# A change to a kernel

A Trainium2 kernel in raw Bass. Each change is traced through the code before it is run; then its result is given, and at the end why.

## The inputs

From the reference program:

~~~python
kernel_name = 'mk_flamingo_gated_d4_seqx_r8_b9ae39'
~~~

The reference program's inputs, by name, type and shape:

~~~text
x: float32 [8, 56, 128]
ctx_1024: float32 [8, 1500, 128]
mask_BxS2_ff1: float32 [8, 1500]
mask_BxS2_bk0: bool [8, 1500]
g_xattn: float32 [4]
g_ffn: float32 [4]
L0_xattn_wq: float32 [128, 128]
L0_xattn_wk: float32 [128, 128]
L0_xattn_wv: float32 [128, 128]
L0_xattn_ln_gamma: float32 [128]
L0_xattn_ln_beta: float32 [128]
L0_xattn_dense_w: float32 [128, 128]
L0_xattn_dense_b: float32 [128]
L0_ffn_w_gate: float32 [512, 128]
L0_ffn_w_up: float32 [512, 128]
L0_ffn_w_down: float32 [128, 512]
L1_xattn_q_w: float32 [128, 128]
L1_xattn_q_b: float32 [128]
L1_xattn_k_w: float32 [128, 128]
L1_xattn_k_b: float32 [128]
L1_xattn_v_w: float32 [128, 128]
L1_xattn_v_b: float32 [128]
L1_xattn_o_w: float32 [128, 128]
L1_xattn_o_b: float32 [128]
L1_ffn_router_w: float32 [16, 128]
L1_ffn_gate_up_w: float32 [16, 128, 256]
L1_ffn_down_w: float32 [16, 128, 128]
L1_ffn_shared_gate_w: float32 [256, 128]
L1_ffn_shared_up_w: float32 [256, 128]
L1_ffn_shared_down_w: float32 [128, 256]
L2_xattn_ln_x_w: float32 [128]
L2_xattn_ln_x_b: float32 [128]
L2_xattn_ln_l_w: float32 [128]
L2_xattn_ln_l_b: float32 [128]
L2_xattn_Wq: float32 [128, 512]
L2_xattn_Wkv: float32 [128, 1024]
L2_xattn_q_scale: float32 [64]
L2_xattn_k_scale: float32 [64]
L2_xattn_Wo: float32 [512, 128]
L2_xattn_ln_o_w: float32 [128]
L2_xattn_ln_o_b: float32 [128]
L2_ffn_w1: float32 [512, 128]
L2_ffn_b1: float32 [512]
L2_ffn_w2: float32 [128, 512]
L2_ffn_b2: float32 [128]
L2_ffn_gamma: float32 [128]
L2_ffn_beta: float32 [128]
L3_xattn_Wv: float32 [128, 128]
L3_xattn_Wk: float32 [128, 128]
L3_xattn_Wq: float32 [128, 128]
L3_xattn_Wo: float32 [128, 128]
L3_xattn_bo: float32 [128]
L3_ffn_gate_w: float32 [8, 128]
L3_ffn_gate_up_w: float32 [8, 1024, 128]
L3_ffn_down_w: float32 [8, 128, 512]
~~~

## The kernel

This version passes the check below. Parts that the changes do not touch are left out, as marked.

~~~python
from contextlib import ExitStack, contextmanager
import numpy as np
import concourse.bass as bass
from concourse import mybir
F32 = mybir.dt.float32
F16 = mybir.dt.float16
BF16 = mybir.dt.bfloat16
U8 = mybir.dt.uint8
ALU = mybir.AluOpType
ACT = mybir.ActivationFunctionType
AX = mybir.AxisListType
D = 128
B = 8
S = 56
N = B * S
NT = 4
TT = N // NT
# ... lines 18 to 21 left out
SP = 64
H16, HD16 = 16, 8
H8, HD8 = 8, 64
I2 = H8 * HD8
FF = 512
# ... lines 27 to 112 left out
class Chain:
    def __init__(self, eng, sem):
        self.eng, self.sem, self.n, self.turns = eng, sem, 0, None
    def step(self, ins):
        ins.then_inc(self.sem, 1)
# ... lines 118 to 120 left out
    def link(self, ins):
        self.step(ins)
# ... lines 123 to 125 left out
        before = self.n
# ... lines 127 to 133 left out
        self.eng, self.sem, self.n = eng, sem, 0
# ... lines 135 to 143 left out
def build(nc, io, out):
    ctx = ExitStack()
    with ctx:
        def sb(name, shape, dt=F32):
            return ctx.enter_context(nc.sbuf_tensor(name, shape, dt))[tuple(slice(0, n) for n in shape)]
        def sem(name):
            return ctx.enter_context(nc.semaphore(name))
# ... lines 151 to 154 left out
        d_att = nc.dram_tensor("d_att", (B, H16, S, HD16), F32).ap()
# ... lines 156 to 239 left out
        y2 = carve([TT, NT, D])
# ... lines 241 to 268 left out
        at0 = carve([S, B, D])
# ... lines 270 to 290 left out
        at[0] = core_end
        clnT_s = [carve([D, 2, CL], F16) for _ in range(2)]
        cln_s = [carve([KP, KT + 1, D]) for _ in range(2)]
        qtT = carve([D, 2, H8, N], F16)
        latT = carve([D, 2, N], F16)
        ctxT = carve([D, H8, N])
        qT2 = ctxT
        sscl = [carve([KP, N]) for _ in range(2)]
        pexp = [carve([KP, N]) for _ in range(2)]
        rnl = carve([S, B, H8])
        at[0] = max(at[0], l1_end)
        m2 = carve([D, H8, D])
        w_kT2 = carve([D, 4, D])
        w_vT2 = carve([D, 4, D])
        w_o2 = carve([D, 4, D])
        w_q2 = carve([D, I2])
        qk_col = carve([D, 2])
        at[0] = core_end
        kst = [carve([D, 4, C], F16) for _ in range(3)]
        v3s = [carve([KP, KT, 192]) for _ in range(2)]
        q3 = arena[:, big_at:big_at + 2 * N].bitcast(F16).rearrange("p (g n) -> p g n", g=4)
        v3c = [arena[0:KP, big2_at + KT * D * p:big2_at + KT * D * p + KT * D].rearrange("p (j d) -> p j d", j=KT) for p in range(2)]
        q_hi = carve([D, N], F16)
        q_lo = carve([D, N], F16)
        qst3 = carve([D, B, 4, 4, S], F16)
        p3 = [carve([KP, 16, S]) for _ in range(2)]
        o3 = carve([D, B, 4, S])
        mx3 = [carve([TT, 2, 4, 3]) for _ in range(2)]
        m3 = carve([TT, 2, 64])
        sm8 = carve([TT, 8, NT, 8])
        wt3 = carve([TT, NT, 8])
        at[0] = core_end
        h3 = [carve([D, 4, N]) for _ in range(2)]
        wh3 = [carve([D, 2, 2 * FF], F16) for _ in range(2)]
        xTh = carve([D, 2, N], F16)
        q_z = wex[0][0:TT, 0:FF].rearrange("p (t d) -> p t d", t=NT)
        q_y = wex[0][0:TT, FF:2 * FF].rearrange("p (t d) -> p t d", t=NT)
        q_xT = wex[1][:, N:2 * N]
        qT0 = arena[:, 28762:28762 + N]
        q_st = wex[1][0:TT, 2 * N:2 * N + 24].rearrange("p (t n) -> p t n", t=NT)
        q_mv = wex[1][0:TT, 2 * N + 24:2 * N + 32].rearrange("p (t n) -> p t n", t=NT)
        q_ve, q_rs, q_nb, q_half = (wex[1][0:TT, 2 * N + 32 + 4 * k:2 * N + 36 + 4 * k] for k in range(4))
        ld_c = [sem(f"context_loaded{i}") for i in range(2)]
        ld_q = sem("queries_loaded")
        q_rows, q_act, q_pe, q_pool = sem("query_norms"), sem("queries_act"), sem("queries_pe"), sem("queries_pool")
        ld_t = [sem(f"turned_context_loaded{i}") for i in range(2)]
        ld_a = [sem(f"first_weights_loaded{i}") for i in range(3)]
        ld_w = sem("weights_loaded")
        a_ready = sem("first_weights_ready")
        st = [sem(f"context_results_stored{i}") for i in range(2)]
        a_full, a_free = sem("act_banks_full"), sem("act_banks_free")
        d_full, d_free = sem("dve_banks_full"), sem("dve_banks_free")
        wsum_in, wsum = sem("weight_sums_ready"), sem("weight_sums_summed")
        w_ready = sem("weights_ready")
        lk_full, lk_taken = sem("later_keys_full"), sem("later_keys_taken")
        lv_full, lv_taken = sem("later_values_full"), sem("later_values_taken")
        l_lo = sem("later_keys_remainders")
        h_used = sem("first_hidden_banks_used")
        ld_x = [sem(f"later_context_loaded{k}") for k in range(4)]
        st_l = [sem(f"later_results_stored{i}") for i in range(SETS)]
        c_var, c_sd = sem("context_variance"), sem("context_deviation")
        l0_var, l0_sd = sem("l0_variance"), sem("l0_deviation")
        l0_kn, l0_kaff = sem("l0_keys_normalised"), sem("l0_keys_affine")
        l0_w, l0_rhs = sem("l0_value_weights"), sem("l0_rhs_ready")
        l0_kp = sem("l0_kprime_ready")
        k_hi_ready, cln_hi = sem("l3_k_hi_ready"), sem("context_hi_ready")
        qt_hi = sem("l2_queries_hi_ready")
        sq_used = sem("l2_squares_used")
        acc_full, acc_used = sem("kv_sums_full"), sem("kv_sums_used")
        rn_sq, rn_sd = sem("l2_key_squares"), sem("l2_key_norms")
        dve_s, pool_s = sem("dve_steps"), sem("pool_steps")
        pe_passed = sem("tensor_waits_passed")
        operand, product = sem("operand_ready"), sem("product_ready")
        to_act, from_act = sem("act_input_ready"), sem("act_output_ready")
        ln_var, ln_rstd = sem("variance_ready"), sem("rstd_ready")
        ctx_done = sem("context_pass_done")
        h_in = [sem(f"hidden_products{m}") for m in range(2)]
# ... lines 368 to 374 stand in the diff
        l1_kq, l1_s, l1_m = sem("l1_key_blocks"), sem("l1_scores"), sem("l1_shifted")
        l1_p, l1_t, l1_pt = sem("l1_probs"), sem("l1_probs_transposed"), sem("l1_probsT_ready")
        l1_o, l1_on, l1_ot = sem("l1_out"), sem("l1_out_normalised"), sem("l1_out_transposed")
        l1_done = sem("l1_pair_done")
        ex_ld = [sem(f"expert_loaded{i}") for i in range(2)]
        ex_ldd = [sem(f"expert_down_loaded{i}") for i in range(2)]
        ex_hi, ex_split = sem("expert_weights_hi_ready"), sem("expert_weights_split")
        ex_gu, ex_act, ex_h = sem("expert_gate_up"), sem("expert_activated"), sem("expert_hidden")
        ex_dn, ex_w, ex_acc = sem("expert_down"), sem("expert_weighted"), sem("expert_added")
        ld_m = sem("layer_weights_loaded")
        st_m = sem("latents_stored")
        l2_ld = [sem(f"l2_loaded{i}") for i in range(2)]
        l2_s, l2_sc, l2_p, l2_pv = sem("l2_sim"), sem("l2_scaled"), sem("l2_probs"), sem("l2_pv_tile")
        l2_m = sem("l2_joined_matrices")
        ld_rn = sem("latent_key_norms_loaded")
        l2_zero = sem("l2_queries_zeroed")
        l2_kn = sem("l2_latent_key_norms")
        l2_acc, l2_den = sem("l2_probs_added"), sem("l2_denominators")
        l2_done = sem("l2_batch_done")
        l3_ld = [[sem(f"l3_keys_loaded{i}_{u}") for u in range(2)] for i in range(3)]
        l3_ldv = [sem(f"l3_values_loaded{i}") for i in range(2)]
        l3_pad = sem("l3_pad_loaded")
        l3_v = sem("l3_values_spread")
        l3_q = sem("l3_queries_ready")
        l3_mx = [sem(f"l3_max_sim{r}") for r in range(2)]
        l3_mxd = sem("l3_max_done")
        l3_dg, l3_sh, l3_row = sem("l3_maxima_ready"), sem("l3_maxima_turned"), sem("l3_shift_rows_ready")
        l3_s0 = sem("l3_sim_upper_heads")
        l3_s, l3_p, l3_pv, l3_o = sem("l3_sim"), sem("l3_probs"), sem("l3_pv_tile"), sem("l3_out_copied")
        l3_done = sem("l3_attention_done")
        st_out = sem("out_stored")
        lat_ready, l3_free, out_ready = sem("latents_ready"), sem("l2_memory_free"), sem("out_ready")
        def query_masks(eng, b, src):
            eng.tensor_tensor(qst3[:, b:b + 1].rearrange("p o g h q -> p (o g) h q"),
                              src.unsqueeze(2).broadcast_to([D, 4, 4, S]),
                              gm4.unsqueeze(1).unsqueeze(3).broadcast_to([D, 4, 4, S]), ALU.mult).then_inc(l3_q, 1)
        block = ctx.enter_context(nc.Block())
        def batch(t, b):
            names = "abcd"[:len(t.shape) - 2]
            return t[bass.ds(b, 1)].rearrange("o p " + " ".join(names) + " -> (o p) " + " ".join(names))
        k3_in = d_k3.rearrange("n g e (d s) c -> n (g e d) s c", s=2)
        def later_context(u):
            at = 500 * ((u - 12) % 3)
            return wex[(u - 12) // 3][:, at:at + 500] if u < 18 else arena[:, SQK_AT + 500 * (u - 18):][:, 0:500]
        def keys_taken(u):
            return (a_free, 3 + a_uses(u) + 7) if u < B else (lk_taken, u - B + 1)
        def values_taken(u):
            return (a_free, 3 + a_uses(u) + 8) if u < B else (lv_taken, u - B + 1)
        @block.sync
        def _(sp):
            def load_context(b, p):
                src = io["ctx"][bass.ds(b, 1)].rearrange("o (p j) d -> (o p) j d", j=KT)
                sp.dma_start(c_in[p][0:112], src[0:112]).then_inc(ld_c[p], 16)
                sp.dma_start(c_in[p][112:KP], src[112:KP]).then_inc(ld_c[p], 16)
            def load_turned(b, p):
                sp.dma_start(cT[p].rearrange("p j n -> p (j n)"), batch(io["ctxT"], b)).then_inc(ld_t[p], 16)
            n_first = 4
            first = [[(ident, io["cst"][:, 0:D]),
                      (vec[:, 0:n_first, :], io["vec"][0:n_first].unsqueeze(0).broadcast_to([D, n_first, D]))],
                     [(w_k3, io["L3_wkT"]), (w_l0[:, 0, :], io["L0_wk"]), (w_l0[:, 1, :], io["L0_wv"])],
                     [(w_v3, io["L3_wvT"]), (em, io["mask"].rearrange("b (p j) -> p b j", j=KT)), (w_k2, io["L2_wk"])]]
            for k, loads in enumerate(first):
                for dst, src in loads:
                    sp.dma_start(dst, src).then_inc(ld_a[k], 16)
                if k == 0:
                    sp.dma_start(x, io["x"].rearrange("(t p) d -> p t d", p=TT)).then_inc(ld_q, 16)
                    load_turned(0, 0)
                    sp.dma_start(w_q0, io["L0_wq"]).then_inc(ld_q, 16)
                    load_context(0, 0)
            load_context(1, 1)
            load_turned(1, 1)
            rest = [(wraw, io["wquant"]), (cst[:, D:CST_N], io["cst"][:, D:CST_N]),
                    (vec[:, n_first:, :], io["vec"][n_first:].unsqueeze(0)
                     .broadcast_to([D, len(V128) - n_first, D])),
                    (sel, io["sel"]), (kmask, io["kmask"].rearrange("b (p j) -> p b j", j=KT)),
                    (w_d0, io["L0_wd"]), (w_r3, io["L3_router"]), (w_q3, io["L3_wqT"]),
                    (w_o3, io["L3_woT"]), (qks, io["qks"].unsqueeze(0).broadcast_to([D, 2, HD8])),
                    (b1v, io["b1"].unsqueeze(0).broadcast_to([D, FF])),
                    (gates, io["gates"].unsqueeze(0).broadcast_to([D, 8]))]
            def store_results(b, p, more=True):
                sp.wait_ge(d_free, 6 * b + 3 + 3)
                sp.dma_start(batch(d_cln, b), cln[p].rearrange("p j d -> p (j d)")).then_inc(st[p], 16)
                if more:
                    sp.wait_ge(a_full, a_uses(b) + 8)
                    load_turned(b + 2, p)
                    sp.wait_ge(l0_rhs, b + 1)
                    load_context(b + 2, p)
                if b == B - 1:
                    store_later(b)
                    sp.wait_ge(ctx_done, 1)
                    sp.dma_start(c56T, io["c56T"]).then_inc(l1_ld, 16)
                sp.wait_ge(d_free, 6 * b + 3 + 6)
                sp.dma_start(batch(d_clnT, b), clnT[p]).then_inc(st[p], 16)
                if b < B - 1:
                    store_later(b)
            def load_later(u):
                b, third = UNITS[u]
                sp.dma_start(later_context(u), io["ctxT"][b][:, 500 * third:500 * third + 500]).then_inc(ld_x[(u - 12) // 3], 16)
            def store_later(u):
                (b, third), h = UNITS[u], u % SETS
                sp.wait_ge(l_lo, u + 1)
                sp.dma_start(k3_in[b, :, :, 500 * third:500 * third + 500], late_k3[h]).then_inc(st_l[h], 16)
                sp.wait_ge(*values_taken(u))
                sp.dma_start(batch(d_v3, b)[:, 4 * D * third:4 * D * third + 4 * D], late_v[h]).then_inc(st_l[h], 16)
            portions = {1: rest[0:1], 2: rest[1:2], 3: rest[2:5], 4: rest[5:9], 5: rest[9:12]}
            for b in range(B):
                store_results(b, b % 2, more=b + 2 < B)
                for dst, src in portions.get(b, ()):
                    sp.dma_start(dst, src).then_inc(ld_w, 16)
                if b >= 2:
                    load_later(10 + b)
                if b == 6:
                    for dst, name in ((w_l1, "L1_w"), (w_col1, "L1_cols"), (w_r1, "L1_router")):
# ... lines 488 to 499 stand in the diff
            for u in range(18, 24):
                load_later(u)
            for u in range(13, 24):
                store_later(u)
                if u == 14:
                    sp.wait_ge(lv_full, 14 - B + 1)
                    load_experts1(0, 0)
                if u == 17:
                    sp.wait_ge(lv_full, 17 - B + 1)
                    load_experts1(1, 1)
            sp.wait_ge(lv_full, 23 - B + 1)
            for dst, name in ((w_kT2, "L2_wkT"), (w_vT2, "L2_wvT"), (w_o2, "L2_wo"), (w_q2, "L2_wq"),
                              (qk_col, "qk_cols")):
                sp.dma_start(dst, io[name]).then_inc(ld_m, 16)
            with sp.Fori(0, E1 // G1 // 2 - 1) as i:
                for p in range(2):
                    g = 2 * i + p
                    sp.wait_ge(ex_dn, G1 * (g + 1))
                    load_experts1(g + 2, p)
            sp.wait_ge(lat_ready, 1)
            sp.dma_start(d_lat.rearrange("(t p) d -> p t d", p=TT), y).then_inc(st_m, 16)
            sp.wait_ge(lat_ready, 2)
            sp.dma_start(d_latT, latT).then_inc(st_m, 16)
            sp.wait_ge(st_m, 32)
            def load_keys2(b, p):
                sp.dma_start(clnT_s[p][:, :, 0:C], batch(d_clnT, b)).then_inc(l2_ld[p], 16)
                sp.dma_start(clnT_s[p][:, :, C:CL], d_latT[:, :, bass.ds(b * S, S)]).then_inc(l2_ld[p], 16)
                src = batch(d_cln, b).rearrange("p (j d) -> p j d", j=KT)
                sp.dma_start(cln_s[p][0:112, 0:KT, 0:D], src[0:112]).then_inc(l2_ld[p], 16)
                sp.dma_start(cln_s[p][112:KP, 0:KT, 0:D], src[112:KP]).then_inc(l2_ld[p], 16)
                sp.dma_start(cln_s[p][0:S, KT, 0:D], d_lat[bass.ds(b * S, S), :]).then_inc(l2_ld[p], 16)
            for p in range(2):
                sp.wait_ge(st[p], 32 * (B // 2 + 1))
            for h in range(SETS):
                sp.wait_ge(st_l[h], 32 * 24 // SETS)
            for b in range(2):
                load_keys2(b, b)
            sp.wait_ge(l2_kn, 1)
            sp.dma_start(d_rl.rearrange("(t p) h -> p t h", p=TT), qss[:, 1, :].rearrange("p (t h) -> p t h", t=NT))\
                .then_inc(st_m, 16)
            sp.wait_ge(st_m, 48)
            sp.dma_start(rnl, d_rl.rearrange("(b q) h -> q b h", b=B)).then_inc(ld_rn, 16)
            with sp.Fori(0, B // 2 - 1) as i:
                for p in range(2):
                    b = 2 * i + p
                    sp.wait_ge(l2_pv, (KT + 1) * (b + 1) + 2)
                    load_keys2(b + 2, p)
            def load_keys3(b, p, part):
                cols = (slice(0, 500), slice(500, C))[part]
                src = d_k3[b].rearrange("g e (d s) c -> e s d g c", s=2)
                both = d_k3[b].rearrange("g e r c -> e r g c")
                for hh in range(4):
                    sp.dma_start(kst[p][32 * hh + 8:32 * hh + 24, :, cols], both[hh, :, :, cols]).then_inc(l3_ld[p][part], 16)
                    sp.dma_start(kst[p][32 * hh + 24:32 * hh + 32, :, cols], src[hh, 0, :, :, cols])\
                        .then_inc(l3_ld[p][part], 16)
            def load_values3(b, p):
                src = batch(d_v3, b).rearrange("p (j d) -> p j d", j=KT)
                sp.dma_start(v3c[p][0:112], src[0:112]).then_inc(l3_ldv[p], 16)
                sp.dma_start(v3c[p][112:KP], src[112:KP]).then_inc(l3_ldv[p], 16)
            sp.wait_ge(l3_free, 1)
            for p in range(3):
                for hh in range(4):
                    sp.dma_start(kst[p][32 * hh:32 * hh + 8],
                                 io["pad"][hh % 2]).then_inc(l3_pad, 16)
            for b in range(3):
                for part in range(2):
                    load_keys3(b, b, part)
            sp.wait_ge(l3_free, 2)
            for b in range(2):
                load_values3(b, b)
            for b in range(B - 2):
                if b + 3 < B:
                    sp.wait_ge(l3_s0, KT * b + 4)
                    sp.wait_ge(l3_s, KT * b + 4)
                    load_keys3(b + 3, b % 3, 0)
                sp.wait_ge(l3_v, b + 1)
                load_values3(b + 2, b % 2)
# ... lines 577 to 598 left out
        def _(pe):
# ... lines 600 to 661 left out
                    mm = pe.matmul(ps[0:D, 6 + p, 0:D + 2], kpr[:, j, :], rhs0[:, j, :],
                                   start=(j == 0), stop=(j == KT - 1))
                mm.then_inc(acc_full, 1)
            def l2_keys(turn, p, first_use, tiles=range(KT), bank=0):
                pe.wait_ge(d_free, 6 * turn + 3)
                for j in tiles:
                    k = bank + bank_a(turn, first_use + j)
                    for n, (a, w) in enumerate(((0, 0), (0, 1), (1, 0))):
                        mm = pe.matmul(ps[0:KP, k, :], clnT[p][:, a, KP * j:KP * j + KP], w_k2h[:, w, :],
                                       start=(n == 0), stop=(n == 2))
                    mm.then_inc(a_full, 1)
            def context(b, p, loads, first=False):
                pe.wait_ge(ld_t[p], 16 * loads)
                if first:
                    pe.wait_ge(a_ready, 1)
                for u in range(3):
                    k = bank_d(b, u)
                    for j in range(4):
                        mm = pe.matmul(ps[0:KP, k, D * j:D * j + D], cT[p][:, 4 * u + j, :], w_c,
                                       start=True, stop=True)
                    mm.then_inc(d_full, 1)
                if first:
                    query_rows()
                    pe.wait_ge(ld_a[1], 16 * A_LOADS[1])
                if first:
                    pe.wait_ge(a_ready, 2)
                for u in range(6):
                    k = bank_a(b, u)
                    for j in range(2):
                        mm = pe.matmul(ps[0:KP, k, 256 * j:256 * j + 256], cT[p][:, 2 * u + j, :],
                                       w_l0[:, :, :].rearrange("p a n -> p (a n)"), start=True, stop=True)
                    mm.then_inc(a_full, 1)
                if first:
                    pe.wait_ge(ld_a[2], 16 * A_LOADS[2])
                later_keys(cT[p][:, 0:4, :], bank_a(b, 6)).then_inc(a_full, 1)
                later_values(cT[p][:, 0:4, :], bank_a(b, 7)).then_inc(a_full, 1)
                if not first:
                    l0_sums(b - 1, 1 - p)
                if first:
                    query_columns()
                    pe.wait_ge(a_ready, 3)
                else:
                    l2_keys(b, 1 - p, 8, range(KT // 2))
                pe.wait_ge(d_free, 6 * b + 3 + 3)
                for u in range(3):
                    k = bank_d(b, 3 + u)
                    for j in range(4):
                        mm = pe.transpose(ps[0:D, k, KP * j:KP * j + KP], cln[p][:, 4 * u + j, :],
                                          ident[0:KP, 0:KP])
                    mm.then_inc(d_full, 1)
                if not first and b < B - 1:
                    l2_keys(b, 1 - p, 8, range(KT // 2, KT))
            context(0, 0, 1, first=True)
            for b in range(1, B):
                context(b, b % 2, b // 2 + 1)
            l0_sums(B - 1, 1)
            op.next()
            for b in range(B):
                mm = pe.transpose(ps[0:D, b // 4, D * (b % 4):D * (b % 4) + D], kv_all[:, b, 0:D], ident)
            mm.then_inc(product, 1)
            op.next()
            for b in range(B):
                mm = pe.matmul(ps[0:D, 2 + b // 4, D * (b % 4):D * (b % 4) + D], kvt[:, b, :], w_l0[:, 1, :],
                               start=True, stop=True)
            mm.then_inc(product, 1)
            pe.wait_ge(wsum_in, 2)
            pe.matmul(ps[0:D, 5, 0:5], cs("mean"), mw, start=True, stop=True).then_inc(wsum, 1)
            pe.wait_ge(acc_used, B + 2)
            later(8)
            for b in range(B):
                if b in (0, 3):
                    pe.wait_ge(l0_kv, 1 + b // 3)
                mm = pe.matmul(ps[0:S, 2 + b // 3, 144 * (b % 3):144 * (b % 3) + 144], qT0[:, S * b:S * b + S], kvs[:, b, :],
                               start=True, stop=True)
                if b in (2, 5, 7):
                    mm.then_inc(l0_num, 1)
            pe.wait_ge(l1_ld, L1_LOADS * 16)
            pe.matmul(ps[0:D, 1, 0:N], w_l1[:, 1, :], c56T, start=True, stop=True).then_inc(l1_kv, 1)
# ... lines 740 to 749 stand in the diff
            l2_keys(B, 1, 0, range(KT // 2, KT), bank=3)
            def head_parity(w, r):
                return w.rearrange("p (h r d) -> p r h d", r=2, d=HD16)[:, r]
            for r in range(2):
                pe.matmul(ps[SP * r:SP * r + S, 2, :], cs("mean", 1)[:, 0:S],
                          head_parity(vec[0:1, V128.index("L1_vb"), :], r).unsqueeze(1).broadcast_to([1, B, 8, HD16]),
                          start=True, stop=False, skip_group_check=True)
            for b in range(B):
                for r in range(2):
                    mm = pe.matmul(ps[SP * r:SP * r + S, 2, 64 * b:64 * b + 64], c56T[:, S * b:S * b + S],
                                   head_parity(w_l1[:, 2, :], r), start=False, stop=True, skip_group_check=True)
                    if b == B - 1:
                        mm.then_inc(l1_kv, 1)
            def quantised_ffn(n, first, n_first, second):
                op.next()
                zps = ps[0:D, 0, 0:256].bitcast(BF16)
                for t in range(NT):
                    mm = pe.transpose(zps[:, TT * t:TT * t + TT], zq[:, t, :], ident_h[0:TT, 0:TT])
                mm.then_inc(product, 1)
                op.next()
                for t in range(NT):
                    if n == 0 and t == NT - 1:
                        pe.wait_ge(h_used, 1)
                    for m in range(n_first):
                        pe.matmul(ps[0:TT, h_bank(n, t, m), :], zqT[:, TT * t:TT * t + TT], wquant[:, first + m, :],
                                  start=True, stop=True).then_inc(h_in[m], 1)
                if n == 0:
                    later(13, 14)
                else:
                    keep_clock(26, 7)
                def turn_hidden(t):
                    pe.wait_ge(h_rows, NT * n + t + 1)
                    hps = ps[0:D, 4 + t % 2, 0:256].bitcast(BF16)
                    for c in range(4):
                        mm = pe.transpose(hps[:, TT * c:TT * c + TT], hq[:, t, D * c:D * c + D],
                                          ident_h[0:TT, 0:TT])
                    mm.then_inc(h_turned, 1)
                turn_hidden(0)
                for t in range(NT):
                    if t + 1 < NT:
                        turn_hidden(t + 1)
                    pe.wait_ge(h_cols, NT * n + t + 1)
                    for c in range(4):
                        mm = pe.matmul(ps[0:TT, 2, D * t:D * t + D], hqT[:, c, TT * t:TT * t + TT],
                                       wquant[:, second, D * c:D * c + D], start=(c == 0), stop=(c == 3))
                mm.then_inc(product, 1)
            later(10, 11, 12)
            pe.wait_ge(w_ready, 1)
            pe.wait_ge(l1_ak, 3)
            pe.wait_ge(a_free, a_uses(B) + 3 + KT)
            quantised_ffn(0, 0, 2, 2)
            later(15, 16, 17, 18)
            op.next()
            transposes(z, 0)
            op.next()
            pe.matmul(ps[0:D, 1, 0:N], w_l1[:, 0, :], xT, start=True, stop=True).then_inc(product, 1)
            op.next()
            pe.matmul(ps[0:D, 2, 0:N], cs("rot"), q1T[:, 0:N], start=True, stop=True).then_inc(product, 1)
            later(19)
            op.next()
            def scores1(i):
                pe.wait_ge(l1_kq, i + 1)
                if i:
                    pe.wait_ge(l1_sr, i)
                for e in range(2):
                    at = (2 * i + e) * S
                    for half in range(2):
                        mm = pe.matmul(ps[64 * e:64 * e + 64, half, :], q1T[:, at:at + 64],
                                       kblk[i % 2][:, e, 8 * half:8 * half + 8, :].rearrange("p h s -> p (h s)"),
                                       start=True, stop=True)
                mm.then_inc(l1_s, 1)
            def turn_probs1(i):
                pe.wait_ge(l1_p, i + 1)
                for h in range(8):
                    mm = pe.transpose(ps[0:D, 2 + 2 * (i % 2) + h // 4, D * (h % 4):D * (h % 4) + D],
                                      pr1[i % 2][:, 2 * h:2 * h + 2, :].rearrange("p r s -> p (r s)"), ident)
                mm.then_inc(l1_t, 1)
            def out1(i):
# ... lines 828 to 923 left out
            def sim2(b, p, t):
# ... lines 925 to 928 left out
                for n, (a, q) in enumerate(((0, 0), (0, 1), (1, 0))):
# ... lines 930 to 1009 left out
            def sim3(b, t):
# ... lines 1011 to 1013 left out
                for g in range(4):
                    for r in range(2):
                        rows = slice(64 * r, 64 * r + 64)
# ... lines 1017 to 1061 left out
            for k, names in enumerate((("numA", "numB"), ("denA", "denB"))):
                parts = [(cs(names[0])[:, D * h:D * h + D], o3[:, :, h, :]) for h in range(3)]
                parts += [(cs(names[1]), o3[:, :, 3, :])]
                for n, (w, o) in enumerate(parts):
# ... lines 1066 to 1077 left out
            def gate_up3(e, p, c):
                for m in range(2):
                    at = FF * m + D * c
                    for n, (a, w) in enumerate(((0, 0), (1, 0), (0, 1))):
# ... lines 1082 to 1107 left out
        def _(act):
# ... lines 1109 to 1136 left out
            def context(b, p, loads, first=False, more=True):
                if first:
                    act.wait_ge(ld_q, 32)
                    act.wait_ge(q_rows, 1)
                    for t in range(NT):
                        ins = act.activation(q_z[:, t, :], x[:, t, :], ACT.Identity, bias=q_nb[:, t:t + 1],
                                             scale=q_rs[:, t:t + 1])
                    ins.then_inc(q_act, 1)
# ... lines 1145 to 1147 left out
                if first:
                    act.wait_ge(q_rows, 2)
                    for t in range(NT):
                        ins = act.activation(q_y[:, t, :], ps[0:TT, 7, D * t:D * t + D], ACT.Identity,
                                             bias=q_nb[:, t:t + 1], scale=q_rs[:, t:t + 1])
                    ins.then_inc(q_act, 1)
# ... lines 1154 to 1183 left out
            for ms in (range(0, 3), range(3, 5)):
                for m in ms:
                    ins = act.activation(arena[:, FF * (m % 3):FF * (m % 3) + FF], wraw[:, m, :], ACT.Abs,
                                         accum_out=mw[:, m:m + 1])
                ins.then_inc(wsum_in, 1)
# ... lines 1189 to 1196 left out
            for r in range(2):
                act.wait_ge(l1_kv, 3 + r)
                rows = slice(SP * r, SP * r + S)
# ... lines 1200 to 1287 left out
            def shift_rows3(b):
                act.wait_ge(l3_sh, b + 1)
                for r, heads in ((0, slice(0, 2)), (64, slice(2, 4))):
# ... lines 1291 to 1334 left out
        def _(pool):
# ... lines 1336 to 1390 left out
            def key_blocks(i):
                for e in range(2):
                    at = (2 * i + e) * S
                    ins = pool.tensor_tensor(kblk[i % 2][:, e, :, 0:S], k1T[:, at:at + S].unsqueeze(1)
                                             .broadcast_to([D, 16, S]), cs("hmask").unsqueeze(2)
                                             .broadcast_to([D, 16, S]), ALU.mult)
                    if e == 0:
                        ch.link(ins)
                ins.then_inc(l1_kq, 1)
# ... lines 1400 to 1412 left out
            def add_expert(e, p):
                pool.wait_ge(ex_w, e + 3)
                pool.tensor_tensor(y2, y2, big[:, :, D * p:D * p + D], ALU.add).then_inc(ex_acc, 1)
            rsqrt()
            ch.link(pool.memset(y2, 0.0))
# ... lines 1418 to 1422 left out
            with pool.Fori(0, B // 2) as i:
                for p in range(2):
                    b = 2 * i + p
                    for t in range(KT + 1):
# ... lines 1427 to 1429 left out
                        if t == 0:
                            pool.wait_ge(l2_den, b + 1)
                            ins = pool.tensor_tensor(psum2[p], pexp[(t + p) % 2],
                                                     cs("mean", KP)[:, 0:1].broadcast_to([KP, N]), ALU.mult)
                        else:
                            pool.wait_ge(l2_acc, n + 2)
                            ins = pool.tensor_tensor(psum2[p][0:rows], psum2[p][0:rows], pexp[(t + p) % 2][0:rows],
                                                     ALU.add)
                        ins.then_inc(l2_acc, 1)
# ... lines 1439 to 1465 left out
            ch.link(pool.memset(y2, 0.0))
# ... lines 1467 to 1470 left out
        def _(dve):
# ... lines 1472 to 1560 left out
            def rounded_weights(some):
                ch.sync()
                ch.step(dve.tensor_scalar(wraw[:, some], wraw[:, some], MAGIC, -1.0, ALU.subtract, ALU.max))
            def quantised_weights(some):
                ch.sync()
                dve.tensor_scalar(wquant[:, some], wraw[:, some], 1.0, None, ALU.min).then_inc(w_ready, 1)
# ... lines 1567 to 1618 left out
            def context(b, p, loads, first=False, more=True):
# ... lines 1620 to 1623 left out
                for j in range(KT):
                    if j % 4 == 0:
                        dve.wait_ge(d_full, 6 * b + j // 4 + 1)
                    ins = dve.scalar_tensor_tensor(cln[p][:, j, :], ps[0:KP, 3 + j // 4, D * (j % 4):D * (j % 4) + D],
                                                   sm[:, 6, j:j + 1], spread("L2_xb", KP, 1)[:, 0, :],
                                                   ALU.mult, ALU.add)
                    if j % 4 == 3:
                        ins.then_inc(d_free, 1)
# ... lines 1632 to 1641 left out
                for half in range(1 if more else 2):
                    n_units = 6 if more else 3
                    dve.wait_ge(a_free, a_uses(b) + 3 + n_units * (half + 1))
                    some = slice(2 * n_units * half, 2 * n_units * (half + 1))
                    ch.step(dve.tensor_reduce(sm[:, 10, :].rearrange("p (j a) -> p j a", a=2)[:, some], sq0[:, some],
                                              AX.X, ALU.add))
                ch.sync()
                dve.tensor_scalar(sm[:, 7, :], sm[:, 10, :], 1.0 / D, 1e-6, ALU.mult, ALU.add)\
                    .then_inc(l0_var, 1)
                if first:
                    key_weights()
                else:
                    l0_take(b - 1, 1 - p)
                dve.wait_ge(l0_sd, b + 1)
                ch.link(dve.reciprocal(sm[:, 9, :], sm[:, 8, :]))
                r = sm[:, 9, :].rearrange("p (j a) -> p j a", a=2)
                tt(sm[:, 11, 0:n], r[:, :, 1], em2[:, b, :], ALU.mult)\
                    .then_inc(l0_w, 1)
                tt(kn, kraw, r[:, :, 0:1].broadcast_to([KP, KT, D]), ALU.mult).then_inc(l0_kn, 1)
                if not more:
                    dve.wait_ge(l0_kn, b + 2)
                    ch.link(tt(kn, kn, spread("L0_g", KP, KT), ALU.mult))
                    ch.link(tt(kn, kn, spread("L0_b", KP, KT), ALU.add))
                    dve.tensor_scalar(kpr, kn, 0.0, 1e-6, ALU.max, ALU.add).then_inc(l0_kp, 1)
                if not first:
                    l2_norms(b, 8, range(KT // 2))
                turned_remainders(b, p, range(3 if more else 1))
                if not first and more:
                    l2_norms(b, 8, range(KT // 2, KT))
            def turned_remainders(b, p, units):
                for u in units:
                    dve.wait_ge(cln_hi, 3 * b + u + 1)
                    tt(clnT[p][:, 1, 500 * u:500 * u + 500], ps[0:D, 3 + u, 0:500],
                       clnT[p][:, 0, 500 * u:500 * u + 500], ALU.subtract).then_inc(d_free, 1)
            def query_norm(src, eps):
                for t in range(NT):
                    ch.step(dve.bn_stats(q_st[:, t, :], src(t)))
                ch.sync()
                for t in range(NT):
                    ch.step(dve.bn_aggr(q_mv[:, t, :], q_st[:, t, :]))
                ch.sync()
                dve.tensor_scalar(q_ve, q_mv[:, :, 1], eps, None, ALU.add).then_inc(ln_var, 1)
                rstd_in.next()
                dve.scalar_tensor_tensor(q_nb, q_mv[:, :, 0], -1.0, q_rs, ALU.mult, ALU.mult).then_inc(q_rows, 1)
            ch.link(dve.memset(q_half, -0.5))
            dve.wait_ge(ld_q, 32)
            query_norm(lambda t: x[:, t, :], 1e-5)
            statistics(0, 0, 1)
            l0_weights()
            context(0, 0, 1, first=True)
            for b in range(1, B):
                context(b, b % 2, b // 2 + 1, more=b < B - 1)
            l0_take(B - 1, 1)
            dve.wait_ge(acc_used, B + 2)
            dve.nop().then_inc(ctx_done, 1)
            dve.nop().then_inc(operand, 1)
            turned_remainders(B - 1, 1, range(1, 3))
            ch.link(dve.memset(nhalf, -0.5))
            product_in.next()
            dve.tensor_copy(kvt.rearrange("p b n -> p (b n)"), ps[0:D, 0:2, :].rearrange("p k n -> p (k n)"))\
                .then_inc(operand, 1)
            dve.wait_ge(l0_blk, 1)
            ch.step(tt(ktmp, cs("blk").unsqueeze(1).broadcast_to([D, B, D]),
                       kv_all[:, :, D + 1:D + 2].broadcast_to([D, B, D]), ALU.mult))
            ch.step(tt(kvs[:, :, D:D + 16], cs("hmask").unsqueeze(1).broadcast_to([D, B, 16]),
                       kv_all[:, :, D:D + 1].broadcast_to([D, B, 16]), ALU.mult))
            ch.sync()
            product_in.next()
            for k in range(2):
                some = slice(4 * k, 4 * k + 4)
                ch.link(tt(kvs[:, some, 0:D], ps[0:D, 2 + k, :].rearrange("p (b n) -> p b n", b=4),
                           w_q0.unsqueeze(1).broadcast_to([D, 4, D]), ALU.mult))
                tt(kvs[:, some, 0:D], kvs[:, some, 0:D], ktmp[:, some], ALU.add).then_inc(l0_kv, 1)
            weight_scales()
            for m in range(3):
                scaled_weights(m)
            rounded_weights(slice(0, 3))
            for k in range(3):
                n = 3 if k < 2 else 2
                dve.wait_ge(l0_num, k + 1)
                src = ps[0:S, 2 + k, 0:144 * n].rearrange("p (b n) -> p b n", n=144)
                r = rd0[:, 3 * k:3 * k + n]
                ch.link(dve.tensor_scalar(r, src[:, :, D:D + 16], 1e-6, None, ALU.add))
                ch.link(dve.reciprocal(r, r))
# ... lines 1726 to 1732 stand in the diff
            ch.link(tt(k1T, k1T, cs("cosk"), ALU.mult))
            tt(k1T, k1T, xT3, ALU.add).then_inc(l1_k, 1)
            ch.step(dve.memset(q1T[:, N:N + 8], 0.0))
            small_weights()
            l2_norms(B - 1, 8, range(KT // 2, KT))
            l2_norms(B, 0, range(KT // 2))
            turned(xT2, 2)
            key_biases()
            product_in.next()
            ch.link(tt(y, ps[0:TT, 0, :].rearrange("p (t n) -> p t n", t=NT), spread("L0_db"), ALU.add))
            layernorm(y, y, 1e-6, "L0_g", "L0_b")
            act_in.next()
            residual(0, y)
            for p in range(2):
                dve.wait_ge(st[p], 32 * (B // 2 + 1))
            layernorm(x, z, 1e-5)
            quantise(z, y, zq, ((2, 0), (3, 1)))
            product_in.next()
            dve.tensor_copy(zqT, ps[0:D, 0, 0:256].bitcast(BF16)[:, 0:N]).then_inc(operand, 1)
            l2_norms(B, 0, range(KT // 2, KT))
            dve.wait_ge(sq_used, KT * B + SQ)
            rn_flat = rn[:, :, :, :].rearrange("p b t h -> p (b t h)")
            dve.tensor_scalar(rn_flat, rn_flat, 1e-24, None, ALU.max).then_inc(rn_sq, 1)
            for t in range(NT):
                dve.wait_ge(h_in[1], t + 1)
                act_in.next()
                ch.link(dve.scalar_tensor_tensor(big2[:, t, :], ps[0:TT, h_bank(0, t, 1), :], acol[:, 3, t:t + 1],
                                                 big[:, t, :], ALU.mult, ALU.mult))
                if t == 0:
                    dve.nop().then_inc(h_used, 1)
                ch.step(dve.tensor_reduce(acol[:, 0, t:t + 1], big2[:, t, :], AX.X, ALU.max,
                                          apply_absolute_value=True))
            ch.sync()
            def down(scale_row, bias=None):
                product_in.next()
                for t in range(NT):
                    src = ps[0:TT, 2, D * t:D * t + D]
                    if bias:
                        ch.step(dve.scalar_tensor_tensor(y[:, t, :], src, acol[:, scale_row, t:t + 1],
                                                         spread(bias)[:, t, :], ALU.mult, ALU.add))
                    else:
                        ch.step(dve.tensor_scalar(y[:, t, :], src, acol[:, scale_row, t:t + 1], None, ALU.mult))
                ch.sync()
            quantise(big2, big3, hq, ((4, 2),), ffn=0)
            down(4)
            residual(4, y)
            layernorm(x, z, 1e-5)
            signal(operand)
            turned(xT, 0)
            product_in.next()
            q1 = q1T[:, 0:N]
            dve.tensor_scalar(q1, ps[0:D, 1, 0:N], w_col1[:, 0:1], None, ALU.add).then_inc(operand, 1)
            product_in.next()
            ch.step(tt(xT3, ps[0:D, 2, 0:N], cs("sinq"), ALU.mult))
            ch.link(tt(q1, q1, cs("cosq"), ALU.mult))
            tt(q1, q1, xT3, ALU.add).then_inc(operand, 1)
            def shift1(i):
                sc = sc1[i % 2]
                dve.wait_ge(l1_s, i + 1)
                if i > 1:
                    dve.wait_ge(l1_p, i - 1)
                tt(sc.rearrange("p (k h) s -> p k h s", k=2), ps[:, 0:2, :]
                   .rearrange("p k (h s) -> p k h s", h=8),
                   cs("causal").unsqueeze(1).unsqueeze(1).broadcast_to([D, 2, 8, SP]), ALU.add).then_inc(l1_sr, 1)
                dve.wait_ge(l1_sr, i + 1)
                ch.link(dve.tensor_reduce(m1[:, 0, :], sc, AX.X, ALU.max))
                tt(sc, sc, over(m1[:, 0, :], [D, 16, SP]), ALU.subtract).then_inc(l1_m, 1)
            def normalise1(i):
                dve.wait_ge(l1_o, i + 1)
                if i:
                    dve.wait_ge(l1_ot, i)
                outs = ps[:, 6, 0:8 * 36].rearrange("p (h e r n) -> p e h r n", h=8, e=2, r=2)
                for e in range(2):
                    rows = slice(64 * e, 64 * e + 64)
                    ch.step(dve.reciprocal(m1[rows, 1, :].rearrange("p (h r) -> p h r", r=2), outs[rows, e, :, :, HD16]))
                ch.sync()
                for e in range(2):
                    rows = slice(64 * e, 64 * e + 64)
                    r1 = m1[rows, 1, :].rearrange("p (h r) -> p h r", r=2)
                    ins = tt(o1[rows].rearrange("p (h r d) -> p h r d", h=8, r=2), outs[rows, e, :, :, 0:HD16],
                             r1.unsqueeze(3).broadcast_to([64, 8, 2, HD16]), ALU.mult)
                    if e == 0:
                        ch.step(ins)
                ins.then_inc(l1_on, 1)
# ... lines 1817 to 1853 left out
            def weigh_last(k, e, weight, first):
                dve.wait_ge(ex_acc, first + e + 2)
                residual(k, y2)
# ... lines 1857 to 1940 left out
            def batch2(b, p, first=False):
                for t in range(KT + 1):
# ... lines 1943 to 1947 left out
                    if first and t == 6:
                        rounded_weights(slice(3, 5))
                    if first and t == 8:
                        quantised_weights(slice(3, 5))
# ... lines 1952 to 2055 left out
def kernel(**inputs):
# ... lines 2057 to 2067 left out
    io = {
# ... lines 2069 to 2085 left out
        "L3_wvT": a["L3_xattn_Wv"].T.reshape(D, H16, HD16)[:, SLOT_HEAD].reshape(D, D),
# ... lines 2087 to 2119 left out
~~~

## The check

Each version is built for the chip and then run in the instruction-level simulator with its race detector on. The run must end, and the outputs must be finite and agree with the reference within bounds. A version can fail by a data race, a semaphore race, a deadlock, NaN or inf, wrong values, a read of memory that it has not written, or a refusal by the build. The simulator fills memory that was never written with NaN and refuses most reads of bytes that still belong to an earlier tile.

## Change 1, to the kernel above

~~~diff
--- before.py
+++ after.py
@@ -368,7 +368,8 @@
         h_rows, h_turned, h_cols = sem("hidden_tile_ready"), sem("hidden_tile_turned"), sem("hidden_tile_copied")
         l0_att = sem("l0_attention_ready")
         l0_blk, l0_kv, l0_num = sem("l0_block_weights"), sem("l0_joined_sums"), sem("l0_numerators")
-        l0_st, l0_ld = sem("l0_attention_stored"), sem("l0_attention_loaded")
+        l0_st = [sem(f"l0_attention_stored{k}") for k in range(3)]
+        l0_ld = sem("l0_attention_loaded")
         l1_ld, l1_zero = sem("l1_loaded"), sem("l1_padding_set")
         l1_kv, l1_ak = sem("l1_keys_values_products"), sem("l1_keys_values_copied")
         l1_k, l1_sr = sem("l1_keys_ready"), sem("l1_scores_read")
@@ -488,12 +489,16 @@
                         sp.dma_start(dst, io[name]).then_inc(l1_ld, 16)
             def load_experts1(g, p):
                 sp.dma_start(wex[p][:, 0:G1 * 3 * D], batch(io["L1_ex"], g)).then_inc(ex_ld[p], 16)
-            sp.wait_ge(l0_att, 1)
-            sp.dma_start(d_att.rearrange("b h n e -> n (b h) e"), at0.rearrange("n b (h e) -> n (b h) e", h=H16))\
-                .then_inc(l0_st, 16)
-            sp.wait_ge(l0_st, 16)
-            sp.dma_start(y2, d_att.rearrange("b h n e -> (b h n e)").rearrange("(t p d) -> p t d", p=TT, d=D))\
-                .then_inc(l0_ld, 16)
+            for k in range(3):
+                some = slice(3 * k, min(3 * k + 3, B))
+                sp.wait_ge(l0_att, k + 1)
+                sp.dma_start(d_att[some].rearrange("b h n e -> n (b h) e"),
+                             at0[:, some].rearrange("n b (h e) -> n (b h) e", h=H16)).then_inc(l0_st[k], 16)
+            att_rows = d_att.rearrange("b h n e -> (b h n e)").rearrange("(t p d) -> p t d", p=TT, d=D)
+            for k, some in enumerate((slice(0, 3), slice(3, NT))):
+                for st_k in (l0_st[0:2], l0_st[2:3])[k]:
+                    sp.wait_ge(st_k, 16)
+                sp.dma_start(y2[:, some], att_rows[:, some]).then_inc(l0_ld, 16)
             for u in range(8, 13):
                 store_later(u)
             sp.wait_ge(rn_sq, 1)
@@ -740,10 +745,10 @@
             pe.wait_ge(l1_ak, 1)
             pe.matmul(ps[0:D, 0, 0:N], cs("rot"), k1T, start=True, stop=True).then_inc(l1_kv, 1)
             later(9)
-            pe.wait_ge(l0_att, 1)
+            pe.wait_ge(l0_att, 3)
             l2_keys(B - 1, 0, 8, range(KT // 2, KT), bank=3)
             l2_keys(B, 1, 0, range(KT // 2), bank=3)
-            pe.wait_ge(l0_ld, 16)
+            pe.wait_ge(l0_ld, 32)
             transposes(y2, 2)
             op.next()
             by_tokens(xT2, w_d0[:, :], 0)
@@ -1726,7 +1731,7 @@
                 ins = tt(at0[:, 3 * k:3 * k + n].rearrange("p b (h e) -> p b h e", e=8),
                          src[:, :, 0:D].rearrange("p b (h e) -> p b h e", e=8),
                          r.unsqueeze(3).broadcast_to([S, n, 16, 8]), ALU.mult)
-            ins.then_inc(l0_att, 1)
+                ins.then_inc(l0_att, 1)
             quantised_weights(slice(0, 3))
             dve.wait_ge(l1_kv, 2)
             ch.step(tt(xT3, ps[0:D, 0, 0:N], cs("sink"), ALU.mult))
~~~

### Trace

1. Hunks in order. (a) `l0_st` becomes a list of three semaphores and `l0_ld` stays single. (b) On the sync queue, one store of `at0` into `d_att` becomes three stores of 3, 3 and 2 batches, and one load of `y2` becomes two loads of tiles 0 to 2 and tile 3. (c) On PE, the wait on `l0_att` goes from 1 to 3 and the wait on `l0_ld` from 16 to 32. (d) On DVE, the increment of `l0_att` moves into the loop over k.

2. Names and semaphore count. `l0_st[0:2]`, `l0_st[2:3]` and `l0_st[k]` are all list uses, and the removed lines are the only printed scalar uses. The comprehension variable in `build` is local. Totalling the printed `sem(...)` calls gives about 145 semaphores before the change, and two more are added. The Trainium skill gives 256 per NeuronCore, of which some are reserved.

3. DVE loop. k = 0: n = 3, `dve.wait_ge(l0_num, 1)`, `r = rd0[:, 0:3]`, bank 2, writes `at0[:, 0:3]`, `l0_att` becomes 1. k = 1: bank 3, `at0[:, 3:6]`, value 2. k = 2: n = 2, bank 4, `at0[:, 6:8]`, value 3. Each tt comes after a linked `reciprocal` and carries its own increment, so value k+1 means that the writes of batches 3k to 3k+n-1 have completed. The tt previously had no increment for k = 0 and 1, so no second update is stacked on it in the printed line.

4. Does each store read only finished columns? SP trip k = 0: `some` = 0:3, waits for `l0_att` 1. k = 1: 3:6, waits for 2. k = 2: slice(6, min(9, 8)) = 6:8, waits for 3. These slices match the DVE slices of step 3 exactly. Store 0 can run while DVE writes batches 3 to 5, but per partition these are elements 0 to 383 against 384 to 767, so no bytes are shared.

5. Shapes. `at0` is [56, 8, 128], and its slice rearranges to [56, 48, 8]. Merging b and h needs 16·8 = 128, the batch step, which holds. On the DRAM side `d_att[0:3]` has steps 7168 for b and 448 for h; 16·448 = 7168, so the merge holds and the shape is [56, 48, 8]. The last trip gives [56, 32, 8] on both sides. The partition stays in dim 0 of the SBUF pattern, as the skill's SBUF page demands. With 56 partitions k is 14 engines, hence 4·48 = 192 short runs per engine, far under 65,535.

6. Which batches does each load need? `att_rows` splits 57344 elements as t·14336 + p·128 + d. One batch is 16·56·8 = 7168 elements, so tile t holds batches 2t and 2t+1. Tiles 0 to 2 cover elements 0 to 43007, which is batches 0 to 5; these belong to stores 0 and 1. Tile 3 is elements 43008 to 57343, batches 6 and 7, store 2 only. A split at tile 2 would have been harmless too, but a first load of four tiles would not; the code takes three.

7. Are the loads ordered behind those stores? The first trip loops over `l0_st[0:2]` and waits for 16 on each before the load; the second waits for 16 on `l0_st[2]`. The skill's DMA page says that a shared queue does not order a read behind a write and that only the full 16 means all data has landed. Each in-flight store has its own semaphore, so one store's early engine increments cannot meet another's wait. That is the hazard of a shared count, and three separate names remove it.

8. Load 0 may be in flight while store 2 still writes `d_att`. The store's lowest element is 6·7168 = 43008 and the load's highest is 43007. The ranges touch without overlapping, so there is no DRAM race even if extents are compared as plain intervals.

9. The two loads share `l0_ld`. Could the wait be met early? The total possible is 16 + 16 = 32, and PE waits for `l0_ld` 32 before `transposes(y2, 2)`. Both loads must be complete for that value, so sharing is sound here. The destinations `y2[:, 0:3]` and `y2[:, 3:4]` are disjoint and together fill all four tiles.

10. Does load 0 now overwrite something too soon? Formerly the load followed completion of the whole store. Now it can begin with store 2 still reading `at0[:, 6:8]`. `y2` and `at0` are separate carves; `y2` also serves the later `pool.memset(y2, 0.0)` phases. The `at[0]` moves in lines 242 to 267 are left out, so a shared address cannot be wholly excluded, but nothing printed puts the two in the same place. As for DVE work, SP has passed `wait_ge(l0_att, 3)` before either load, the same point as the old count of 1, so earlier owners of `y2` are as far along as before.

11. PE's PSUM guard. `pe.wait_ge(l0_att, 3)` precedes `l2_keys(..., bank=3)`, which may write banks that DVE reads in trips 1 and 2. Leaving 1 would have let PE write under DVE's read of banks 3 and 4, a same-bank collision; 3 restores the old meaning. The matmuls between the last `l0_num` and this wait write bank 1 and bank 0, and `later(9)` is unchanged.

12. Reuse of `at0`. Anything ordered after PE's `l0_ld` 32 is behind load 1, which is behind `l0_st[2]`, while load 0 is behind stores 0 and 1. So 32 still implies that all three stores have finished reading `at0`.

13. Deadlock? DVE's three trips need only `l0_num` 1, 2 and 3, which PE gives in one run before its wait on `l0_att`. SP's waits follow DVE alone and then its own DMAs. No printed path has DVE waiting on a `y2` load before trip 2, so there is no new cycle.

14. Other readers of `l0_att` in the omitted lines of ACT or POOL, if any, cannot be seen; a wait for 1 there would now pass two trips early. The printed users are all updated.

15. Weighing. No printed line yields a fault. The riskiest new access is load 0 of `d_att` while store 2 is in flight. It is closed by `for st_k in (l0_st[0:2], l0_st[2:3])[k]` together with the tile boundary at element 43008. The remaining risk is an unseen wait on `l0_att` or an unseen address overlap. The forecast is that the version passes.

Verdict before the run: it passes the check (chance of passing: 92 in 100).

### Result

The version passed the check.

## Why change 1 passed

A near version failed with a semaphore race:

~~~text
SemaphoreRace: SP (I-192) waits for semaphore $173 l0_attention_stored >= 32, which can be met by SP (I-186) (incremented it to 16), SP (I-188) (incremented it to 32) and also by SP (I-188) (incremented it to 32), SP (I-190) (incremented it to 48): on hardware the wait may pass after either.
~~~

From that version to this one:

~~~diff
--- before.py
+++ after.py
@@ -369,5 +369,6 @@
         l0_att = sem("l0_attention_ready")
         l0_blk, l0_kv, l0_num = sem("l0_block_weights"), sem("l0_joined_sums"), sem("l0_numerators")
-        l0_st, l0_ld = sem("l0_attention_stored"), sem("l0_attention_loaded")
+        l0_st = [sem(f"l0_attention_stored{k}") for k in range(3)]
+        l0_ld = sem("l0_attention_loaded")
         l1_ld, l1_zero = sem("l1_loaded"), sem("l1_padding_set")
         l1_kv, l1_ak = sem("l1_keys_values_products"), sem("l1_keys_values_copied")
@@ -493,8 +494,9 @@
                 sp.wait_ge(l0_att, k + 1)
                 sp.dma_start(d_att[some].rearrange("b h n e -> n (b h) e"),
-                             at0[:, some].rearrange("n b (h e) -> n (b h) e", h=H16)).then_inc(l0_st, 16)
+                             at0[:, some].rearrange("n b (h e) -> n (b h) e", h=H16)).then_inc(l0_st[k], 16)
             att_rows = d_att.rearrange("b h n e -> (b h n e)").rearrange("(t p d) -> p t d", p=TT, d=D)
             for k, some in enumerate((slice(0, 3), slice(3, NT))):
-                sp.wait_ge(l0_st, 16 * (k + 2))
+                for st_k in (l0_st[0:2], l0_st[2:3])[k]:
+                    sp.wait_ge(st_k, 16)
                 sp.dma_start(y2[:, some], att_rows[:, some]).then_inc(l0_ld, 16)
             for u in range(8, 13):
~~~

The riskiest place is the load of `y2[:, 0:3]`, issued while the store of batches 6 to 7 may still be in flight. Tiles 0 to 2 hold `d_att` elements 0 to 43007, which are batches 0 to 5, so the load must follow the stores of batches 0 to 2 and 3 to 5. It need not follow the third store, which starts at element 43008.

`for st_k in (l0_st[0:2], l0_st[2:3])[k]:` with `sp.wait_ge(st_k, 16)` waits for exactly those two stores, since `.then_inc(l0_st[k], 16)` gives each store its own semaphore.

The near version added all three stores into one semaphore and waited for `16 * (k + 2)`, which is 32 for the first load. Its message names a wait `>= 32` that SP I-186 with I-188 can meet, or I-188 with I-190. The second case leaves out the first store, and early engine increments of the later stores can help fill the count before the first has landed.

The rule is in the message, and the DMA skill page supports it: only the full count means that data has landed, the writes of DMAs in flight are not ordered, and where a wait counts only some of them, those it counts need a semaphore apart from the others, unless the others are ordered after that wait or after the ones it counts. The near version's second wait, 48, is the whole total of three stores. `l0_ld` may stay shared because PE waits for its full 32.

On a chip. No chip run of this version is shown, and a pass in the simulator leaves that open.

The trace in hindsight. Step 7 decided it: separate semaphores stop one store's increments from meeting another's wait, which is what the near version's message shows. Step 6 supplies the other half, and its numbers recount: 112·128 = 14336 per tile, 7168 per batch, so three tiles are six batches. Step 9 rightly separates `l0_ld`, whose 32 is the full total.



Step 10 on the address of `y2` against `at0`, step 11 on the banks that `l2_keys` reaches through `bank_a`, step 13 on unseen paths and step 14 on other waits for `l0_att` rested on left-out lines. The clean run settles these doubts for the simulator: no race, deadlock or wrong value was reported.

To carry over. When one DMA is split into several and a reader waits for only some of them, check that those stores have their own semaphores, or that every increment not waited for is ordered after the wait or after the increments it counts, and that the reader's element range ends where the unawaited store begins. A shared count is sound where the wait is for the total of all its increments.
